# A change to a kernel

A Trainium2 kernel in raw Bass. Each change is traced through the code before it is run; then its result is given, and at the end why.

## The inputs

The reference program's inputs, by name, type and shape:

~~~text
x: float32 [50000, 160]
src: int32 [25000]
dst: int32 [25000]
edge_attr_4: float32 [25000, 4]
edge_attr_64: float32 [25000, 64]
node_vec1: float32 [50000, 1]
L0_gnn_Wm_ss: float32 [64, 64]
L0_gnn_Wm_vv: float32 [32, 64]
L0_gnn_Wm_sv: float32 [64, 32]
L0_gnn_Wm_vs: float32 [32, 32]
L0_gnn_Lm_s: float32 [64, 64]
L0_gnn_Lm_v: float32 [32, 32]
L0_gnn_Wu_ss: float32 [64, 64, 64]
L0_gnn_Wu_vv: float32 [32, 32, 64]
L0_gnn_Wu_sv: float32 [64, 32, 32]
L0_gnn_Wu_vs: float32 [32, 64, 32]
L0_gnn_Lu_s: float32 [64, 64]
L0_gnn_Lu_v: float32 [32, 32]
L1_gnn_lin1_ws: float32 [64, 64]
L1_gnn_lin1_wv: float32 [32, 32]
L1_gnn_fc_w1: float32 [64, 64]
L1_gnn_fc_w2: float32 [64, 224]
L1_gnn_sc_ws: float32 [64, 96]
L1_gnn_sc_wv: float32 [32, 32]
L1_gnn_lin2_ws: float32 [96, 96]
L1_gnn_lin2_wv: float32 [128, 32]
~~~

## The kernel

This version passes the check below. Parts that the changes do not touch are left out, as marked.

~~~python
from contextlib import ExitStack
import concourse.bass as bass
from concourse import mybir
import math
P = 125
NP = 128
F32 = mybir.dt.float32
I32 = mybir.dt.int32
ALU = mybir.AluOpType
ACT = mybir.ActivationFunctionType
AX = mybir.AxisListType
S0, V0, D = 64, 32, 160
VD = 3 * V0
# ... lines 14 to 65 left out
def stage_weights(nc, T, W, sem, NT, DR):
    with ExitStack() as ctx, nc.Block() as block:
        loaded, cleared, scaled, eye_added, sel_made, turned, turn_copied, attr_stored, sums_laid = (sem("w_" + n) for n in (
            "loaded", "cleared", "scaled", "eye", "sel_made", "turned", "turn_copied", "attr_stored", "sums_laid"))
# ... lines 70 to 192 left out
        def _(dve):
# ... lines 194 to 202 left out
            dve.wait_ge(scaled, len(scales) + len(moves))
# ... lines 204 to 209 left out
        def _(act):
# ... lines 211 to 214 left out
            for out, ap, c in moves:
                nc.scalar.mul(out, ap, c).then_inc(scaled, 1)
            act.wait_ge(turned, 1)
            for k, (t, n) in enumerate(blocks):
                at = slice(k % 4 * P, (k % 4 + 1) * P)
                nc.scalar.copy(attr[k // 4][0:4 * n, at], ps_attr[k // 4][0:4 * n, at]).then_inc(turn_copied, 1)
            act.wait_ge(turned, 2)
            nc.scalar.copy(T["sum_x"][:, :, :].rearrange("p k w -> p (k w)"), ps_sum[:, 0:64])
            nc.scalar.copy(T["sum_a"][:, :, :].rearrange("p k w -> p (k w)"), ps_sum[:, 64:192]).then_inc(sums_laid, 1)
            act.wait_ge(sums_laid, 1)
            for ap, c in scales:
                nc.scalar.mul(ap, ap, c).then_inc(scaled, 1)
            act.wait_ge(scaled, len(scales) + len(moves))
def stage_nodes0(nc, T, W, sem, N, NT, DR):
# ... lines 229 to 232 left out
    with ExitStack() as ctx:
# ... lines 234 to 266 left out
        with nc.Block() as block:
# ... lines 268 to 308 left out
            def _(dve):
# ... lines 310 to 321 left out
                def scales(turn, b):
# ... lines 323 to 326 left out
                    nc.vector.scalar_tensor_tensor(shift[b][:, :], mv[b][:, :, 0], -1.0, rstd[b][:, :], ALU.mult,
                                                   ALU.mult).then_inc(shift_done, 1)
# ... lines 329 to 353 left out
                in_turns(dve, NRP, CB, (scales, 2, NCH), (stats, 3, NCH), (compare, 0, NRP), (add, 0, NCH), (repeats, -1, NRP))
                dve.wait_ge(rep_done, NRP)
                target = same[0][:, :, :].rearrange("p k q -> p (k q)")[:, 0:2 * NT]
                toward = hit[0][:, :, :].rearrange("p k q -> p (k q)")[:, 0:2 * NT]
                flat = "p k t -> p (k t)"
                nc.vector.tensor_copy(target, T["idx"][:, :, :].rearrange(flat)).then_inc(target_done, 1)
                dve.wait_ge(target_done, 1)
                nc.vector.tensor_scalar(toward, target, -1.0, T["spare"][:, 0:1], ALU.mult, ALU.add).then_inc(target_done, 1)
                dve.wait_ge(target_done, 2)
                nc.vector.tensor_tensor(toward, toward, rep[:, :, :].rearrange(flat), ALU.mult).then_inc(target_done, 1)
                dve.wait_ge(target_done, 3)
                nc.vector.tensor_tensor(T["put"][:, :, :].rearrange(flat), toward, target, ALU.add).then_inc(target_done, 1)
                dve.wait_ge(target_done, 4)
            @block.gpsimd
            def _(pool):
                def mask(turn, b):
                    c = CB * turn + b
                    pool.wait_ge(compared, c + 1)
                    wait_for(pool, rep_done, c - 2, NRP)
                    nc.gpsimd.tensor_tensor(hit[b % 3][:, :, :], same[b % 3][:, :, :], bcast(T["earlier"][:, :], 1, 2 * TPC),
                                            ALU.mult).then_inc(masked, 1)
                def copy_ends(turn, b):
                    c = CB * turn + b
                    pool.wait_ge(h_done, c + 1)
                    wait_for(pool, hT_made, 2 * (c - 1), 2 * NCH)
                    waits_alone(pool, T)
                    nc.gpsimd.tensor_copy(ends[b % 2][:, :, :], ht[b][:, :, 2 * S0:D]).then_inc(ends_copied, 1)
                in_turns(pool, NRP, CB, (mask, 0, NRP), (copy_ends, 2, NCH))
            @block.scalar
            def _(act):
                def root(turn, b):
                    c = CB * turn + b
                    act.wait_ge(var_done, c + 1)
                    if reused(turn):
                        act.wait_ge(rstd_done, c - CB + 1)
                    nc.scalar.activation(std[b][:, :], mv[b][:, :, 1], ACT.Sqrt, bias=T["eps"][:, 0:1]).then_inc(std_done, 1)
                def relu(turn, b):
                    c = CB * turn + b
                    act.wait_ge(shift_done, c + 1)
                    act.wait_ge(h_stored[b], 16 * turn)
                    for r in range(RPC):
                        ins = nc.scalar.activation(ht[b][:, r, :], xt[b][:, r, :], ACT.Relu,
                                                   bias=shift[b][:, r:r + 1], scale=rstd[b][:, r:r + 1])
                    ins.then_inc(h_done, 1)
                def copy(turn, b, h):
                    c = CB * turn + b
                    act.wait_ge(hT_made, 2 * c + h + 1)
                    wait_for(act, lin_made, 4 * (c - 2) + 2 * h + 2, 4 * NCH)
                    nc.scalar.copy(hT[b % 2][h][:, :], ps_h[h][:, 0:4 * NP])
                    nc.scalar.copy(hT_end[b % 2][h][:, :], ps_e[h][:, 0:NP]).then_inc(hT_copied, 1)
                in_turns(act, NCH, CB, (lambda turn, b: copy(turn, b, 0), 1, NCH), (relu, 2, NCH),
                         (lambda turn, b: copy(turn, b, 1), 1, NCH), (root, 3, NCH))
            @block.tensor
            def _(pe):
                def turn_h(turn, b, h):
                    c = CB * turn + b
                    pe.wait_ge(h_done, c + 1)
                    wait_for(pe, hT_copied, 2 * (c - 1) + h + 1, 2 * NCH)
                    for r in range(4):
                        nc.tensor.transpose(ps_h[h][:, r * NP:(r + 1) * NP], ht[b][:, 4 * h + r, 0:2 * S0],
                                            T["ident"][:, :])
                    pe.wait_ge(ends_copied, c + 1)
                    nc.tensor.transpose(ps_e[h][:, 0:NP], ends[b % 2][:, 4 * h:4 * h + 4, :].rearrange("p r d -> p (r d)"),
                                        T["ident"][:, :]).then_inc(hT_made, 1)
                def linear(turn, b, h):
                    c = CB * turn + b
                    pe.wait_ge(hT_copied, 2 * c + h + 1)
                    for q in (2 * h, 2 * h + 1):
                        wait_for(pe, base_added, 4 * (c - 1) + q + 1, 4 * NCH)
                        for r in range(2):
                            m = (2 * q + r) % 4 * NP
                            nc.tensor.matmul(ps_o[q][0:NP, r * D:(r + 1) * D], hT[b % 2][h][:, m:m + NP],
                                             T["w_lin"][:, :], start=(r == 0), stop=False)
                        ends = slice(q % 2 * 2 * VE, (q % 2 + 1) * 2 * VE)
                        nc.tensor.matmul(ps_o[q][0:NP, 0:2 * D].rearrange("p (r d) -> p r d", r=2)[:, :, S0:D],
                                         hT_end[b % 2][h][ends, :],
                                         T["w_lin_end"][ends, :].rearrange("p (r d) -> p r d", r=2),
                                         start=False, stop=True).then_inc(lin_made, 1)
                in_turns(pe, NCH, CB, (lambda turn, b: turn_h(turn, b, 0), 1, NCH), (lambda turn, b: linear(turn, b, 0), 0, NCH),
                         (lambda turn, b: turn_h(turn, b, 1), 1, NCH), (lambda turn, b: linear(turn, b, 1), 0, NCH))
def stage_edges0(nc, T, W, sem, N, NT, DR):
    NG = NT // TPG
    GE = TPG * P
    SS, VV = "PPPPDDDDDDDDDDDD", "PDPPDPPDPPDP"
    BOTH = SS + VV
    OF = {e: [q for q, x in enumerate(BOTH) if x == e] for e in "DP"}
    NS = {e: SS.count(e) for e in "DP"}
    NB = {"D": 4, "P": 4}
    LEAD = {"out": -1, "turn": 1, "msg": 1}
    OUT_AFTER = {2: 0, 4: 1, 7: 2, 9: 3}
    TURN_AFTER = {10: 0, 11: 1, 12: 2, 13: 3}
    MSG_AT, P1_USED_AT, P2_AT, ADD_AT = 1, 2, 3, 4
    VV_AT = {0: (0, 1), 1: (2,), 2: (3, 4), 3: (5,), 4: (6, 7), 5: (8,), 6: (9, 10), 7: (11,)}
    RING = [("out", 0), ("out", 1), ("out", 2), ("out", 3), ("turn", 0), ("turn", 1), ("turn", 2), ("turn", 3), ("msg", 0)]
    def ring_at(c, kind, k):
        if isinstance(c, int):
            s, at = c - LEAD[kind], RING.index((kind, k))
            exists = lambda step, part: 0 <= step + LEAD[part[0]] < NG
            return sum(exists(step, part) for step in range(-2, s) for part in RING) + sum(
                exists(s, part) for part in RING[:at])
        first = 1 + LEAD[kind]
        return c * len(RING) + (ring_at(first, kind, k) - first * len(RING))
    def ring_bank(c, b, kind, k):
        if isinstance(c, int):
            return ring_at(c, kind, k) % 2
        return ring_at(2 + b, kind, k) % 2
    def vector_bank(c, b, rest):
        return (ring_bank(c, b, "msg", 0) + 1 - rest) % 2
    ZW = N * AGW // NP // NT
    ag_v = [DR[n][0:N, :].rearrange("n d -> (n d)").rearrange("(p f) -> p f", p=NP) for n in ("agg", "agg_odd")]
    MOST = 1 << 20
    with ExitStack() as ctx:
        def sb(name, shape, dt=F32):
            return ctx.enter_context(nc.sbuf_tensor(name, shape, dt))
        def pb(name):
            return ctx.enter_context(nc.psum_tensor(name, [128, 512], F32))
        rows = [sb(f"e0_rows{b}", [P, TPG, 2, D]) for b in range(2)]
        vec, twin = sb("e0_vec", [P, TPG, 2, VD]), sb("e0_twin", [P, TPG, 2, S0])
        sT = [sb(f"e0_sT{b}", [2 * S0, GE]) for b in range(2)]
        xT_v, aT_v = sb("e0_xT_v", [VD, GE]), sb("e0_aT_v", [VD, GE])
        hT_s, hT_v = sb("e0_hT_s", [2 * S0, GE]), sb("e0_hT_v", [VD, GE])
        far_v, dir_v, turn_v = sb("e0_far_v", [VD, GE]), sb("e0_dir_v", [VD, GE]), sb("e0_turn_v", [VD, GE])
        dist, dirs = sb("e0_dist", [2 * S0, GE]), sb("e0_dirs", [VD, GE])
        x_s, a_s = sb("e0_x_s", [128, 4, GE]), sb("e0_a_s", [128, 8, GE])
        x_v, a_v = sb("e0_x_v", [128, 3, 2, GE]), sb("e0_a_v", [128, 3, 4, GE])
        duo = {e: [sb(f"e0_duo{e}{k}", [128, 2, GE]) for k in range(NB[e])] for e in "DP"}
        prod = [sb(f"e0_prod{k}", [128, 3, GE]) for k in range(3)]
        sums, uT_v = sb("e0_sums", [128, GE]), sb("e0_uT_v", [VD, GE])
        upd, total = sb("e0_upd", [P, TPG, D]), sb("e0_total", [P, TPG, X1W])
        src_rows, same = sb("e0_src_rows", [NP, TPG, P], I32), sb("e0_same", [P, TPG, P])
        ends = [sb(f"e0_ends{b}", [P, 2, TPG], I32) for b in range(2)]
        put = sb("e0_put", [P, TPG], I32)
        zero = sb("e0_zero", [NP, ZW])
        ps_ring = [pb(f"e0_ps_ring{k}") for k in range(2)]
        ps_y = [pb(f"e0_ps_y{k}") for k in range(4)]
        ps_u, ps_r = pb("e0_ps_u"), pb("e0_ps_r")
        gathered = [sem(f"e0_gathered{b}") for b in range(2)]
        (rows_loaded, attr_loaded, ends_copied, put_copied, vec_copied, ring_made, ring_freed, scaled, p1_made, p1_used,
         p2_made, msg_made, made_d, made_p, duo_summed, y_made, y_used, y_summed, u_copied, r_copied, same_made, added,
         zeroed, agg_cleared, stored, scalar_spread, vector_spread) = (
            sem("e0_" + n) for n in (
                "rows_loaded", "attr_loaded", "ends_copied", "put_copied", "vec_copied", "ring_made", "ring_freed", "scaled",
                "p1_made", "p1_used", "p2_made", "msg_made", "made_d", "made_p", "duo_summed", "y_made", "y_used", "y_summed",
                "u_copied", "r_copied", "same_made", "added", "zeroed", "agg_cleared", "stored",
                "scalar_spread", "vector_spread"))
        made = {"D": made_d, "P": made_p}
        def pipeline(eng, step):
            def steps(turn, b):
                def group(lead):
                    c = 2 * turn + b + lead
                    if isinstance(c, int) and not 0 <= c < NG:
                        return None
                    return c, (b + lead) % 2
                step(group(-1), group(0), group(1), group(2))
            for s in range(-2, 4):
                steps(s // 2, s % 2)
            with eng.Fori(2, NG // 2 - 1) as turn:
                steps(turn, 0)
                steps(turn, 1)
            for s in range(NG - 2, NG + 1):
                steps(s // 2, s % 2)
        def duo_buffer(eng, c, q):
            e = BOTH[q]
            n = OF[e].index(q)
            same_buffer = [k for k in range(len(OF[e])) if k % NB[e] == n % NB[e]]
            if n >= NB[e]:
                wait_for(eng, duo_summed, c * len(BOTH) + OF[e][n - NB[e]] + 1, MOST)
# ... lines 521 to 523 left out
        with nc.Block() as block:
            @block.sync
            def _(sp):
                def attributes(c, b):
                    wait_for(sp, p1_used, c, NG)
                    at = bass.ds(c * GE, GE)
                    for i in range(3):
                        sp.dma_start(dirs[i * V0:(i + 1) * V0, :],
                                     DR["ea_t"][i, at].partition_broadcast(V0)).then_inc(attr_loaded, 16)
                    sp.dma_start(dist[:, :], DR["ea_t"][3, at].partition_broadcast(2 * S0)).then_inc(attr_loaded, 16)
                def rows_of(c, b):
                    wait_for(sp, same_made, c, NG)
                    sp.dma_start(src_rows[:, :, :].rearrange("p t q -> p (t q)"),
                                 W["src_rows"][bass.ds(c * GE, GE)].partition_broadcast(NP)).then_inc(rows_loaded, 16)
# ... lines 538 to 541 left out
                def store_x(c, b):
                    sp.wait_ge(ring_freed, ring_at(c, "turn", 1) + 1)
# ... lines 544 to 548 left out
                    sp.dma_start(DR["x_s"][b], sT[b][0:S0, :]).then_inc(stored, 16)
                    sp.dma_start(DR["x_v"][b], xT_v[:, :]).then_inc(stored, 16)
# ... lines 551 to 559 left out
                def store_a_s(c, b):
                    sp.wait_ge(ring_freed, ring_at(c, "msg", 0) + 1)
                    waits_alone(sp, T)
                    sp.dma_start(DR["a_s"][b], sT[b][S0:2 * S0, :]).then_inc(stored, 16)
# ... lines 564 to 614 left out
            def _(pool):
                def indices(c, b):
                    wait_for(pool, ring_made, ring_at(c - 2, "turn", 3) + 1 if not isinstance(c, int) or c >= 2 else 0, MOST)
                    wait_for(pool, vec_copied, c - 1, NG)
                    waits_alone(pool, T)
                    nc.gpsimd.tensor_copy(ends[b][:, :, :], T["idx"][:, :, bass.ds(c * TPG, TPG)]).then_inc(ends_copied, 1)
                    pool.wait_ge(ends_copied, c + 1)
                    waits_alone(pool, T)
                def gather(c, b, j):
                    pool.indirect_dma_start(rows[b][:, j, 0, :], None, DR["h0"],
                                            bass.IndirectOffsetOnAxis(ends[b][:, 0, j:j + 1], 0)).then_inc(gathered[b], 16)
                    pool.indirect_dma_start(rows[b][:, j, 1, :], None, DR["h0"],
                                            bass.IndirectOffsetOnAxis(ends[b][:, 1, j:j + 1], 0)).then_inc(gathered[b], 16)
                def pairs_scalar(c, b, q):
                    if OF["P"][0] == q:
                        pool.wait_ge(scalar_spread, 192 * (c + 1))
                    out = duo_buffer(pool, c, q)
                    k, m = q // 4, q % 4
                    nc.gpsimd.tensor_tensor(out[:, :, :], bcast(x_s[:, k, :], 1, 2), a_s[:, 2 * m:2 * m + 2, :],
                                            ALU.mult).then_inc(made_p, 1)
                def pairs_vector(c, b, q):
                    if OF["P"][NS["P"]] == len(SS) + q:
                        pool.wait_ge(vector_spread, 288 * (c + 1))
                    out = duo_buffer(pool, c, len(SS) + q)
                    i, k, m = q // 4, q % 4 // 2, q % 2
                    nc.gpsimd.tensor_tensor(out[:, :, :], bcast(x_v[:, i, k, :], 1, 2), a_v[:, i, 2 * m:2 * m + 2, :],
                                            ALU.mult).then_inc(made_p, 1)
                def targets(c, b):
                    wait_for(pool, added, 16 * TPG * c, MOST)
                    waits_alone(pool, T)
                    nc.gpsimd.tensor_copy(put[:, :], T["put"][:, 0, bass.ds(c * TPG, TPG)]).then_inc(put_copied, 1)
                    pool.wait_ge(put_copied, c + 1)
                def scatter(c, b, j):
                    pool.wait_ge(ring_freed, ring_at(c, "out", 2 + j // 2) + 1)
                    wait_for(pool, added, 16 * (TPG * c + j), MOST)
                    waits_alone(pool, T)
                    pool.indirect_dma_start(DR["x1"], bass.IndirectOffsetOnAxis(put[:, j:j + 1], 0),
                                            total[:, j, :], None, compute_op=ALU.add).then_inc(added, 16)
                def step(o, c, n, n2):
                    if n2:
                        indices(*n2)
                        for j in range(TPG):
                            gather(*n2, j)
                    if o:
                        targets(*o)
                        scatter(*o, 0)
                    j = 0
                    for q in range(len(VV)):
                        if VV[q] == "P":
                            if c:
                                pairs_vector(*c, q)
                            j += 1
                            if o and j in (2, 4, 6):
                                scatter(*o, j // 2)
                    for q in range(len(SS)):
                        if n and SS[q] == "P":
                            pairs_scalar(*n, q)
                nc.gpsimd.memset(total[:, :, :], 0.0).then_inc(zeroed, 1)
                pool.wait_ge(zeroed, 2)
                pipeline(pool, step)
                pool.wait_ge(added, 16 * NT)
            @block.vector
            def _(dve):
                def compare(c, b):
                    dve.wait_ge(rows_loaded, 16 * (c + 1))
                    mine = T["idx"][:, 0, bass.ds(c * TPG, TPG)]
                    nc.vector.tensor_tensor(same[:, :, :], src_rows[0:P, :, :], bcast(mine, 2, P),
                                            ALU.is_equal).then_inc(same_made, 1)
                def pairs_scalar(c, b, q):
                    if OF["D"][0] == q:
                        dve.wait_ge(scalar_spread, 192 * (c + 1))
                    out = duo_buffer(dve, c, q)
                    k, m = q // 4, q % 4
                    nc.vector.tensor_tensor(out[:, :, :], bcast(x_s[:, k, :], 1, 2), a_s[:, 2 * m:2 * m + 2, :],
                                            ALU.mult).then_inc(made_d, 1)
                def pairs_vector(c, b, q):
                    if OF["D"][NS["D"]] == len(SS) + q:
                        dve.wait_ge(vector_spread, 288 * (c + 1))
                    out = duo_buffer(dve, c, len(SS) + q)
                    i, k, m = q // 4, q % 4 // 2, q % 2
# ... lines 695 to 706 stand in the diff
                def add_message(c, b):
                    dve.wait_ge(p2_made, c + 1)
                    nc.vector.tensor_tensor(aT_v[:, :], ps_ring[vector_bank(c, b, 1)][0:VD, 0:GE], turn_v[:, :], ALU.add).then_inc(msg_made, 1)
                def weigh(c, b, y):
                    dve.wait_ge(y_made, 16 * c + y + 1)
                    wait_for(dve, y_summed, 16 * c + max(0, y - 2), MOST)
                    a, w = y // 2, ps_y[y % 4][:, 0:GE]
                    by = a_v[:, :, a // 2, :] if y % 2 == 0 else x_v[:, :, a // 4, :]
                    nc.vector.tensor_tensor(prod[y % 3][:, :, :], bcast(w, 1, 3), by, ALU.mult).then_inc(y_used, 1)
                def step(o, c, n, n2):
                    if o:
                        compare(*o)
                    if c:
                        for q in range(len(SS)):
                            if SS[q] == "D":
                                pairs_scalar(*c, q)
                    if n:
                        scale(*n)
                    for a in range(8):
                        for q in VV_AT.get(a, ()):
                            if c and VV[q] == "D":
                                pairs_vector(*c, q)
                        if n and a == P1_USED_AT:
                            turn_message(*n)
                        if n and a == ADD_AT:
                            add_message(*n)
                        if c:
                            weigh(*c, 2 * a)
                            weigh(*c, 2 * a + 1)
                nc.vector.memset(zero[:, :], 0.0).then_inc(zeroed, 1)
                pipeline(dve, step)
            @block.scalar
            def _(act):
                def made_in(c, b, kind, k):
                    act.wait_ge(ring_made, ring_at(c, kind, k) + 1)
                    return ps_ring[ring_bank(c, b, kind, k)]
                def order_vec(c, b):
                    act.wait_ge(gathered[b], 64 * (c + 2 - b))
                    nc.scalar.copy(twin[:, :, :, :], bcast(rows[b][:, :, 1, 0:S0], 2, 2))
                    nc.scalar.copy(vec[:, :, :, :].rearrange("p t k (i u) -> p (t k) i u", i=3),
                                   rows[b][:, :, :, S0:D].rearrange("p t k (u i) -> p (t k) i u", i=3)).then_inc(vec_copied, 1)
                def copy_turned(c, b, k):
# ... lines 749 to 756 stand in the diff
                def copy_sums(c, b):
                    act.wait_ge(duo_summed, (c + 1) * len(BOTH))
                    nc.scalar.copy(sums[:, :], ps_u[:, 0:GE]).then_inc(u_copied, 1)
                def copy_vector_sums(c, b):
                    act.wait_ge(y_summed, 16 * (c + 1))
                    nc.scalar.copy(uT_v[:, :], ps_r[0:VD, 0:GE]).then_inc(r_copied, 1)
                def copy_out(c, b, k):
                    x = made_in(c, b, "out", k)
                    h = slice(k % 2 * 2, k % 2 * 2 + 2)
                    if k >= 2:
                        wait_for(act, added, 16 * (TPG * (c - 1) + 2 * (k - 1)), MOST)
                    out = upd[:, h, :] if k < 2 else total[:, h, 0:D]
                    nc.scalar.copy(out, x[0:P, 0:2 * D].rearrange("p (t d) -> p t d", t=2)).then_inc(ring_freed, 1)
                def step(o, c, n, n2):
                    if o:
                        copy_vector_sums(*o)
                    for q in range(len(SS)):
                        if q in OUT_AFTER and o:
                            copy_out(*o, OUT_AFTER[q])
                        if q == 8 and n:
                            order_vec(*n)
                        if q in TURN_AFTER and n:
                            copy_turned(*n, TURN_AFTER[q])
                    if n:
                        copy_message(*n)
                    if c:
                        copy_sums(*c)
                act.wait_ge(zeroed, 2)
                pipeline(act, step)
            @block.tensor
            def _(pe):
                eye = T["ident"][0:P, 0:P]
                def free_in(c, b, kind, k):
                    wait_for(pe, ring_freed, ring_at(c, kind, k) - 1, MOST)
                    return ps_ring[ring_bank(c, b, kind, k)]
                def sum_duo(c, b, q):
                    e = BOTH[q]
                    if q == 0:
                        wait_for(pe, u_copied, c, NG)
                    pe.wait_ge(made[e], c * len(OF[e]) + OF[e].index(q) + 1)
                    x = duo[e][OF[e].index(q) % NB[e]]
                    if q < len(SS):
                        first = 2 * q
                    else:
                        v = q - len(SS)
                        first = 32 + 4 * (v % 4 // 2) + 2 * (v % 2)
                    for n in range(2):
                        half = slice(n * S0, (n + 1) * S0)
                        ins = nc.tensor.matmul(ps_u[half, 0:GE], T["w_pair"][:, first + n, :], x[:, n, :],
                                               start=(q == 0), stop=(q == len(BOTH) - 1))
                    ins.then_inc(duo_summed, 1)
                def turn(c, b, k):
                    if k == 0:
                        pe.wait_ge(vec_copied, c + 1)
                    if k < 2:
                        wait_for(pe, (p1_used, msg_made)[k], c, NG)
                    x = free_in(c, b, "turn", k)
                    waits_alone(pe, T)
                    for j in range(TPG):
                        if k % 2:
                            ins = nc.tensor.transpose(x[0:VD, j * P:(j + 1) * P], vec[:, j, k // 2, :], eye)
                        elif k:
                            ins = nc.tensor.transpose(x[0:2 * S0, j * P:(j + 1) * P],
                                                      twin[:, j, :, :].rearrange("p k u -> p (k u)"), eye)
                        else:
                            ins = nc.tensor.transpose(x[0:S0, j * P:(j + 1) * P], rows[b][:, j, 0, 0:S0], eye)
                    ins.then_inc(ring_made, 1)
                def message(c, b):
                    pe.wait_ge(scaled, c + 1)
                    x = free_in(c, b, "msg", 0)
                    waits_alone(pe, T)
                    ws, wv = T["w_msg_s"], T["w_msg_v"]
                    nc.tensor.matmul(x[S0:2 * S0, 0:GE], ws[:, 0:S0], hT_s[:, :], start=True, stop=False)
                    nc.tensor.matmul(x[S0:2 * S0, 0:GE], wv[:, 0:S0], dir_v[:, :], start=False, stop=True).then_inc(ring_made, 1)
                    pe.wait_ge(ring_freed, ring_at(c, "msg", 0))
                    nc.tensor.matmul(ps_ring[vector_bank(c, b, 0)][0:VD, 0:GE], ws[0:S0, S0:S0 + VD], hT_s[0:S0, :], start=True,
                                     stop=True).then_inc(p1_made, 1)
                def message_rest(c, b):
                    pe.wait_ge(p1_used, c + 1)
                    pe.wait_ge(ring_freed, ring_at(c, "msg", 0) + 1)
                    x, wv = ps_ring[vector_bank(c, b, 1)], T["w_msg_v"]
                    nc.tensor.matmul(x[0:VD, 0:GE], wv[:, S0:S0 + VD], far_v[:, :], start=True, stop=False)
                    nc.tensor.matmul(x[0:VD, 0:GE], wv[:, S0 + VD:S0 + 2 * VD], hT_v[:, :], start=False,
                                     stop=True).then_inc(p2_made, 1)
                def vector_weights(c, b, a):
                    wait_for(pe, y_used, 16 * c + 2 * a - 2, MOST)
                    for y, part in ((2 * a, slice(0, S0)), (2 * a + 1, slice(S0, 2 * S0))):
                        nc.tensor.matmul(ps_y[y % 4][:, 0:GE], T["w_vec"][part, a, :], sT[b][part, :], start=True,
                                         stop=True).then_inc(y_made, 1)
                def sum_vector(c, b, y):
# ... lines 847 to 851 left out
                    for i in range(3):
                        ins = nc.tensor.matmul(ps_r[32 * i:32 * i + 32, 0:GE], w, prod[y % 3][:, i, :], start=(y == 0),
                                               stop=(y == 15))
                    ins.then_inc(y_summed, 1)
                def out_rows(c, b, k):
# ... lines 857 to 866 left out
                    ins.then_inc(ring_made, 1)
                def sum_tiles(c, b, k):
                    if k == 2:
                        pe.wait_ge(same_made, c + 1)
                    pe.wait_ge(ring_freed, ring_at(c, "out", k - 2) + 1)
# ... lines 872 to 875 left out
                    ins.then_inc(ring_made, 1)
                def step(o, c, n, n2):
                    for q in range(len(SS)):
# ... lines 879 to 889 left out
                    for a in range(8):
                        if c and a < 7:
                            vector_weights(*c, a + 1)
                        for q in VV_AT.get(a, ()):
                            if c:
                                sum_duo(*c, len(SS) + q)
# ... lines 896 to 906 left out
def stage_edges1(nc, T, W, sem, NT, DR):
    NGR = NT // TPG
    es_v = W["edge_attr_64"].rearrange("(p t) c -> p (t c)", p=P)
    with ExitStack() as ctx:
# ... lines 911 to 929 left out
        hT_s = sb("e1_hT_s", [2 * S0, 2 * P])
        hT_v = sb("e1_hT_v", [VD, TPG * P])
# ... lines 932 to 964 left out
        with nc.Block() as block:
# ... lines 966 to 1009 left out
            def _(dve):
# ... lines 1011 to 1021 left out
                def scales(turn, b):
# ... lines 1023 to 1026 left out
                    nc.vector.scalar_tensor_tensor(shift[b][:, :], mv[b][:, :, 0], -1.0, rstd[b][:, :], ALU.mult,
                                                   ALU.mult).then_inc(shift_done, 1)
                def attributes(turn, b):
# ... lines 1030 to 1032 left out
                    nc.vector.tensor_tensor(ea[b][:, :, 0:4], att, a.broadcast_to([P, TPG, 4]), ALU.mult)
                    nc.vector.tensor_tensor(ea[b][:, :, 4:6], att[:, :, 1:3], a.broadcast_to([P, TPG, 2]),
                                            ALU.mult).then_inc(ea_done, 1)
# ... lines 1036 to 1043 left out
                def silu(turn, b):
# ... lines 1045 to 1047 left out
                    nc.vector.tensor_tensor(hid[:, :], ps_hid[:, 0:2 * P], sig[:, :], ALU.mult).then_inc(silu_done, 1)
                def messages(turn, b):
# ... lines 1050 to 1059 left out
                    tt(ws[:, :, :, :], f[:, :, 0:128].rearrange("p t (k c) -> p t k c", k=2),
                       bcast(hs[b][:, :, :], 2, 2), ALU.mult).then_inc(mid_step, 1)
                    tt(w3e[:, :, :], f[:, :, 128:160], e0.broadcast_to([P, TPG, V0]), ALU.mult).then_inc(mid_step, 1)
                    tt(dots[:, :, :, :], v[:, :, 0:3, :], bcast(e1, 3, V0), ALU.mult).then_inc(mid_step, 1)
                    tt(cr1[:, :, :, :], v[:, :, 1:4, :], bcast(ea[b][:, :, 3:6], 3, V0), ALU.mult).then_inc(mid_step, 1)
                    tt(cr2[:, :, :, :], v[:, :, 2:5, :], bcast(ea[b][:, :, 2:5], 3, V0), ALU.mult).then_inc(mid_step, 1)
                    dve.wait_ge(mid_step, MID * g + 1)
                    tt(mid_s[:, :, 0:64], ws[:, :, 0, :], e0.broadcast_to([P, TPG, 64]), ALU.mult).then_inc(mid_step, 1)
                    tt(mid_v[:, :, :, 0:64], bcast(ws[:, :, 1, :], 2, 3), bcast(e1, 3, 64), ALU.mult).then_inc(mid_step, 1)
                    dve.wait_ge(mid_step, MID * g + 5)
                    tt(mid_v[:, :, :, 64:96], v[:, :, 0:3, :], bcast(w3e[:, :, :], 2, 3), ALU.mult).then_inc(mid_step, 1)
# ... lines 1071 to 1075 left out
                    tt(mid_v[:, :, :, 96:128], cr1[:, :, :, :], bcast(f[:, :, 192:224], 2, 3), ALU.mult).then_inc(mid_step, 1)
                    tt(mid_s[:, :, 64:96], dot[:, :, :], f[:, :, 160:192], ALU.mult).then_inc(mid_done, 1)
                in_turns(dve, NGR, GB, (scales, 3, NGR), (attributes, 3, NGR), (stats, 4, NGR), (compare, 1, NGR), (messages, 0, NGR), (silu, 2, NGR))
            @block.scalar
            def _(act):
# ... lines 1081 to 1103 left out
                def copy_es(turn, b):
# ... lines 1105 to 1107 left out
                    nc.scalar.copy(esT[:, :], ps_esT[:, 0:2 * P]).then_inc(es_copied, 1)
# ... lines 1109 to 1113 left out
                def copy_h1(turn, b):
# ... lines 1115 to 1117 left out
                    nc.scalar.copy(hT_s[:, :], ps_hT_s[:, 0:2 * P])
                    nc.scalar.copy(hT_v[:, :], ps_hT_v[0:VD, 0:TPG * P]).then_inc(h1_copied, 1)
                def copy_products(turn, b):
# ... lines 1121 to 1124 left out
                    for k in range(2):
                        ins = nc.scalar.copy(fc[b][:, k:TPG:2, :],
# ... lines 1127 to 1129 left out
                    for k in range(2):
                        o = ps_lin[k][0:P, 0:2 * D].rearrange("p (t c) -> p t c", t=2)
                        t2 = slice(k, TPG, 2)
                        nc.scalar.copy(hs[b][:, t2, :], o[:, :, 0:S0])
                        nc.scalar.copy(hv[b][:, t2, 0:3, :], o[:, :, S0:D].rearrange("p t (i c) -> p t i c", i=3))
                        ins = nc.scalar.copy(hv[b][:, t2, 3:5, :],
                                             o[:, :, S0:S0 + 64].rearrange("p t (i c) -> p t i c", i=2))
                    ins.then_inc(lin_copied, 1)
                def copy_sums(turn, b):
# ... lines 1139 to 1141 left out
                    nc.scalar.copy(mT_s[:, :], ps_mid_s[0:96, 0:TPG * P])
                    for i in range(3):
                        ins = nc.scalar.copy(mT_v[:, i, :], ps_mid_v[i][:, 0:TPG * P])
                    ins.then_inc(sums_copied, 1)
                def copy_total(turn, b):
# ... lines 1147 to 1151 left out
                    for k in range(2):
                        ins = nc.scalar.copy(total[b][:, 2 * k:2 * k + 2, :],
# ... lines 1154 to 1158 left out
            def _(pe):
# ... lines 1160 to 1191 left out
                def products(turn, b):
# ... lines 1193 to 1202 left out
                    for j in range(TPG):
                        half, cols = half_of(j)
                        o, at = ps_lin[j % 2], j // 2 * D
                        nc.tensor.matmul(o[0:P, at:at + S0], hT_s[half, cols], T["w_in_s"][half, :], start=True, stop=True)
                    for j in range(TPG):
                        o, at = ps_lin[j % 2], j // 2 * D
                        ins = nc.tensor.matmul(o[0:P, at + S0:at + D], hT_v[:, j * P:(j + 1) * P], T["w_in_v"][:, :],
# ... lines 1210 to 1240 left out
def stage_nodes1(nc, T, W, sem, N, DR, out):
# ... lines 1242 to 1244 left out
    with ExitStack() as ctx:
# ... lines 1246 to 1272 left out
        with nc.Block() as block:
# ... lines 1274 to 1297 left out
            def _(dve):
# ... lines 1299 to 1309 left out
                def scales(turn, b):
# ... lines 1311 to 1314 left out
                    for r in range(DVE_ROWS, RPC):
                        ins = nc.vector.tensor_scalar(shift[b][:, r:r + 1], mv[b][:, r, 0:1], rstd[b][:, r:r + 1], -1.0,
                                                      ALU.mult, ALU.mult)
                    ins.then_inc(shift_done, 1)
                def normalise(turn, b):
# ... lines 1320 to 1322 left out
                    for r in range(DVE_ROWS):
                        ins = nc.vector.tensor_scalar(ht[b][:, r, :], xt[b][:, r, 0:D], mv[b][:, r, 0:1],
                                                      rstd[b][:, r:r + 1], ALU.subtract, ALU.mult)
# ... lines 1326 to 1335 left out
                def apply_gate(turn, b):
                    c = CB * turn + b
                    dve.wait_ge(gate_done, c + 1)
                    nc.vector.tensor_tensor(ht[b][:, :, 0:64], pre[b][:, :, 0:64], gate[:, :, 0:64], ALU.mult)
                    nc.vector.tensor_tensor(ht[b][:, :, 64:160].rearrange("p r (w i) -> p r w i", i=3),
                                            pre[b][:, :, 96:192].rearrange("p r (i w) -> p r w i", i=3),
                                            bcast(gate[:, :, 64:96], 3, 3), ALU.mult).then_inc(gated, 1)
# ... lines 1343 to 1345 left out
            def _(pool):
                def scale(turn, b):
                    c = CB * turn + b
                    pool.wait_ge(pre_added, 4 * (c + 1))
                    nc.gpsimd.tensor_tensor(pre[b][:, :, :], pre[b][:, :, :],
                                            xt[b][:, :, D:D + 1].broadcast_to([NP, RPC, AGW]), ALU.mult).then_inc(pre_scaled, 1)
# ... lines 1352 to 1365 left out
            def _(act):
# ... lines 1367 to 1380 left out
                def copy(turn, b, h):
                    c = CB * turn + b
                    act.wait_ge(hT_made, 2 * c + h + 1)
                    wait_for(act, sc_made, 4 * (c - 2) + 2 * h + 2, 4 * NCH)
                    nc.scalar.activation(hT[b % 2][h][:, :], ps_h[h][:, 0:4 * NP], ACT.Relu)
                    nc.scalar.activation(hT_end[b % 2][h][:, :], ps_e[h][:, 0:NP], ACT.Relu).then_inc(hT_copied, 1)
# ... lines 1387 to 1391 left out
                in_turns(act, NCH, CB, (lambda turn, b: copy(turn, b, 0), 1, NCH), (sigmoid, -1, NCH),
                         (lambda turn, b: copy(turn, b, 1), 1, NCH), (relu, 2, NCH), (root, 3, NCH))
# ... lines 1394 to 1482 left out
~~~

## The check

Each version is built for the chip and then run in the instruction-level simulator with its race detector on. The run must end, and the outputs must be finite and agree with the reference within bounds. A version can fail by a data race, a semaphore race, a deadlock, NaN or inf, wrong values, a read of memory that it has not written, or a refusal by the build. The simulator fills memory that was never written with NaN and refuses most reads of bytes that still belong to an earlier tile.

## Change 1, to the kernel above

~~~diff
--- before.py
+++ after.py
@@ -695,12 +695,13 @@
                     nc.vector.tensor_tensor(out[:, :, :], bcast(x_v[:, i, k, :], 1, 2), a_v[:, i, 2 * m:2 * m + 2, :],
                                             ALU.mult).then_inc(made_d, 1)
                 def scale(c, b):
+                    turned_s, turned_v = (ps_ring[ring_bank(c, b, "turn", k)] for k in (2, 3))
+                    dve.wait_ge(attr_loaded, 64 * (c + 1))
+                    dve.wait_ge(ring_freed, ring_at(c, "turn", 2) + 1)
+                    nc.vector.tensor_tensor(hT_s[S0:2 * S0, :], turned_s[S0:2 * S0, 0:GE], dist[S0:2 * S0, :], ALU.mult)
                     dve.wait_ge(ring_freed, ring_at(c, "turn", 3) + 1)
-                    dve.wait_ge(attr_loaded, 64 * (c + 1))
-                    far_s = hT_s[S0:2 * S0, :]
-                    nc.vector.tensor_tensor(far_s, far_s, dist[S0:2 * S0, :], ALU.mult)
-                    nc.vector.tensor_tensor(far_v[:, :], hT_v[:, :], dist[0:VD, :], ALU.mult)
-                    nc.vector.tensor_tensor(dir_v[:, :], hT_v[:, :], dirs[:, :], ALU.mult).then_inc(scaled, 1)
+                    nc.vector.tensor_tensor(far_v[:, :], turned_v[0:VD, 0:GE], dist[0:VD, :], ALU.mult)
+                    nc.vector.tensor_tensor(dir_v[:, :], turned_v[0:VD, 0:GE], dirs[:, :], ALU.mult).then_inc(scaled, 1)
                 def turn_message(c, b):
                     dve.wait_ge(p1_made, c + 1)
                     nc.vector.tensor_tensor(turn_v[:, :], ps_ring[vector_bank(c, b, 0)][0:VD, 0:GE], dirs[:, :], ALU.mult).then_inc(p1_used, 1)
@@ -749,8 +750,8 @@
                     x = made_in(c, b, "turn", k)
                     if k == 0:
                         wait_for(act, y_made, 16 * (c - 1), MOST)
-                    out = (sT[b][0:S0, :], xT_v[:, :], hT_s[:, :], hT_v[:, :])[k]
-                    nc.scalar.copy(out, x[0:(S0, VD, 2 * S0, VD)[k], 0:GE]).then_inc(ring_freed, 1)
+                    out = (sT[b][0:S0, :], xT_v[:, :], hT_s[0:S0, :], hT_v[:, :])[k]
+                    nc.scalar.copy(out, x[0:(VD if k % 2 else S0), 0:GE]).then_inc(ring_freed, 1)
                 def copy_message(c, b):
                     x = made_in(c, b, "msg", 0)
                     nc.scalar.copy(sT[b][S0:2 * S0, :], x[S0:2 * S0, 0:GE]).then_inc(ring_freed, 1)
~~~

### Trace

**1. Hunks in order.**
- `scale`: binds `turned_s`, `turned_v` to the `ps_ring` banks of "turn" 2 and 3. It waits `attr_loaded`, then `ring_freed` for turn 2, and makes `hT_s[64:128]` from PSUM. It then waits `ring_freed` for turn 3 and makes `far_v`, `dir_v` from PSUM. `scaled` is still incremented by the third product.
- `copy_turned`: for k=2 the output shrinks to `hT_s[0:64]`, and the source rows become `VD if k % 2 else S0`.

**2. Shapes and legality.** The k=0 copy has 64 rows to 64 rows, k=1 has 96, k=2 has 64 and k=3 has 96, so each source matches its output. GE is TPG·125. The twin transpose writes `x[0:2 * S0, j * P:(j + 1) * P]`, so PSUM rows 64..127 are written over all GE columns: `twin` holds two copies of 64. The k=3 transpose writes rows 0..95, which `turned_v[0:VD, 0:GE]` reads. Each new product has one PSUM and one SBUF input, F32, with an SBUF output. The Trainium skill's PSUM page allows at most one PSUM tensor input for a VectorE instruction, and that is kept. Start partitions are 64/64/64, then 0/0/0. Nothing here has two SBUF tensor inputs, so the hang over different start quadrants cannot begin at these instructions.

**3. Ring positions by hand.** For c=0 (step -1) only turns and msg exist: turn 0..3 at 0..3, msg at 4. DVE waits 3, then 4; the banks are 0 and 1, with msg in bank 0. For c=1 (step 0), turns are at 5..8 and msg at 9; DVE waits 8 and 9, on banks 1 and 0. For c=2 (step 1), four "out" tiles come first at 10..13, turns are at 14..17 and msg at 18. For c=5 in the loop, turn 2 is at 5·9 + (16 - 18) = 43; counting directly gives 10 + 27 + 6 = 43. The dynamic bank uses `ring_at(2 + b, ...)`; with b the parity of c and nine tiles per step, the parity agrees. At c=NG-1 the integer form lies on the same line. `made_in` and `free_in` use the same function, so DVE addresses the bank that PE filled.

**4. Can PE overwrite turn 2 while DVE reads it?** The ACT copy has already incremented `ring_freed`, which formerly meant that nobody needed the bank. The next ring tile is turn 3, in the other bank. The next tile in turn 2's bank is msg, and `message` begins with `pe.wait_ge(scaled, c + 1)`. For c=0, PE needs `scaled` 1 before writing position 4. The `scaled` increment sits on the third product, and ACT/DVE are strict FIFO by the Trainium skill's tensor-engine page. The first product therefore precedes it. That wait also guards the msg tile from the new read.

**5. Can PE overwrite turn 3?** Its bank is next used by p1: `vector_bank(c, b, 0)` is msg bank + 1, so bank 1 for c=0. The p1 matmul follows the same `scaled` wait in `message`. The ring tile after msg in this bank (position 5 for c=0, or the next step's "out" 0 in the middle) has a `free_in` threshold of only 4, already met by the ACT copy. Does it run ahead of the DVE read? Ring numbering puts msg before it: a threshold of `ring_at(msg) + 1` in `made_in` and an increment on msg make sense only with msg issued first. PE has then passed `scaled`. The PE step's own lines are partly left out, but no printed `ring_made` or `ring_freed` threshold fits another order.

**6. Bank conflicts with ACT.** DVE reads turn 2's bank only after ACT's turn 2 copy has completed. ACT may meanwhile copy turn 3, and PE may write turn 3, both in the other bank. DVE reads turn 3's bank after ACT's turn 3 copy. ACT's next ring access is msg through `made_in`, which needs PE's msg and hence `scaled`. So no two engines share a bank during the new reads. `ps_y`, `ps_u` and `ps_r` are other banks.

**7. Write into `hT_s[64:128]` against PE's read for the previous group.** Before, ACT's full copy was first to overwrite these rows. Now DVE is. For c=1, `ring_freed` >= 8 requires ACT's turn 2 copy, hence `ring_made` for position 7. That transpose follows the c=0 msg and p1 matmuls on PE, and the tensor-engine page states that matmuls complete in program order. The old readers are finished. No other printed writer touches the upper half now, so the two engines write disjoint partitions.

**8. `far_v` and `dir_v`.** `dir_v` is last read by `message(c-1)`, covered as in step 7. `far_v` is read in `message_rest(c-1)`. Turn 1 on PE waits `msg_made` >= c, which needs `p2_made`, incremented by the matmul after the one reading `far_v`. DVE also executes `add_message(c-1)` itself after waiting `p2_made`. Either path covers the overwrite.

**9. Does PE still see ACT's parts of the operands?** `hT_s[0:64]` is copied before `ring_freed` for turn 2, and DVE waits for that before `scaled`. `hT_v`, read in `message_rest`, is no longer read by DVE at all. Was its ordering lost with the read? The line `dve.wait_ge(ring_freed, ring_at(c, "turn", 3) + 1)` stays ahead of `scaled`, so PE's wait still carries it. The next ACT overwrite of `hT_v` needs `ring_made` for turn 3 of the next group, behind PE's `message_rest` through the `msg_made` wait.

**10. Attributes.** `attr_loaded` reaches 64·(c+1) with all four loads of the group, 16 each, so `dist` and `dirs` are both complete. The wait moved first, ahead of every product. Reloading waits `p1_used`, which follows the new reads on DVE.

**11. Deadlock or semaphore race?** The set of conditions before `scaled` is the old one plus turn 2's threshold, which is one below turn 3's threshold. No DVE work stood between the old waits, so swapping them adds no cycle. `ring_freed` is incremented only by ACT in the printed lines, in ring order; DVE's two thresholds rise (3 and 4, 8 and 9, 43+1 and 44+1).

**12. Neighbours on DVE.** The removed in-place product was the only reader of the unscaled upper half. The three new products do not read each other's outputs, so no same-engine read-after-write is introduced. Following `turn_message` reads p1's bank after `p1_made`, as before.

**13. Weighing.** The riskiest new access is DVE reading ring banks that `ring_freed` already calls free. `pe.wait_ge(scaled, c + 1)` in `message` closes it for msg, p1 and all later ring tiles; the alternating bank closes turn 3 against turn 2. Shapes, values and initialisation agree. The remaining doubt is the PE step order in the left-out lines. The forecast is a pass.

Verdict before the run: it passes the check (chance of passing: 93 in 100).

### Result

The version passed the check. It also gave the right result on a Trainium2 chip.

## Why change 1 passed

A near version failed with a data race:

~~~text
PsumBankConflict: PSUM bank conflict (core 0): Activation READ(e0_ps_ring1) and the earlier DVE READ(e0_ps_ring1) both use PSUM bank 1, partitions 0-31, and nothing orders them: the earlier instruction is DVE instruction #1299 and engine Activation is only synchronized with DVE instructions through #1296.
Prior Instruction I-4693 : DVE TensorTensor out=[dt.float32@e0_dir_v_set:[[500, 96], [1, 500]]] in=[dt.float32@e0_ps_ring1_set:[[512, 96], [1, 500]], dt.float32@e0_dirs_set:[[500, 96], [1, 500]]] op=AluOpType.mult  update:S[e0_scaled]++1
[cut]
~~~

From that version to this one:

~~~diff
--- before.py
+++ after.py
@@ -435,5 +435,5 @@
     NG = NT // TPG
     GE = TPG * P
-    SS, VV = "PPPPDDDDDDDDDDDD", "PPDPPDPPDPPD"
+    SS, VV = "PPPPDDDDDDDDDDDD", "PDPPDPPDPPDP"
     BOTH = SS + VV
     OF = {e: [q for q, x in enumerate(BOTH) if x == e] for e in "DP"}
@@ -698,7 +698,7 @@
                     turned_s, turned_v = (ps_ring[ring_bank(c, b, "turn", k)] for k in (2, 3))
                     dve.wait_ge(attr_loaded, 64 * (c + 1))
-                    dve.wait_ge(ring_made, ring_at(c, "turn", 2) + 1)
+                    dve.wait_ge(ring_freed, ring_at(c, "turn", 2) + 1)
                     nc.vector.tensor_tensor(hT_s[S0:2 * S0, :], turned_s[S0:2 * S0, 0:GE], dist[S0:2 * S0, :], ALU.mult)
-                    dve.wait_ge(ring_made, ring_at(c, "turn", 3) + 1)
+                    dve.wait_ge(ring_freed, ring_at(c, "turn", 3) + 1)
                     nc.vector.tensor_tensor(far_v[:, :], turned_v[0:VD, 0:GE], dist[0:VD, :], ALU.mult)
                     nc.vector.tensor_tensor(dir_v[:, :], turned_v[0:VD, 0:GE], dirs[:, :], ALU.mult).then_inc(scaled, 1)
~~~

The place where this could most easily break is a ring bank read by two engines. `scale` now reads turns 2 and 3 from `ps_ring` on DVE, while `copy_turned` reads the same tiles on ACT. The passing version orders them with `dve.wait_ge(ring_freed, ring_at(c, "turn", 2) + 1)` and the same wait for turn 3. The increment sits on ACT's copy itself, so DVE reads after ACT.

The near version waited on `ring_made` there, and the same PE increment also releases `made_in` on ACT. Its message names a DVE product into `e0_dir_v` reading `e0_ps_ring1` and an Activation read of that bank, with nothing ordering them. The Activation instruction is not printed; likely it is the turn 3 copy. The rule comes from the message and the PSUM page: two engines may not access one bank and quadrant at once, two reads included. The `VV` hunk only moves products between engines.

The other risk is PE reusing a bank that ACT has already marked freed. `pe.wait_ge(scaled, c + 1)` in `message` stands before msg and p1, and `scaled` is incremented by the last of the three products.

The trace in hindsight. The forecast was right. Step 6 decided it: DVE reads each bank only after ACT's copy, which is exactly what the near version lacked; steps 4 and 5 add the guard against PE. Recounted: turns at 2 and 3 for c=0, 7 and 8 for c=1, 16 and 17 for c=2, and 43 for turn 2 at c=5; the waits 3, 4, 8, 9 and the `free_in` threshold 4 for position 5 also hold. Step 5 inferred PE's issue order, since the body of its `step` is partly left out; the simulator pass and the right result on the chip support that order for this program.

To carry over. When a second engine starts reading a PSUM tile that another engine copies out, check that its wait is on the copy's completion and not only on the matmul's, since two engines' reads of one bank and quadrant also conflict. Then check that the tile's next writer waits for the new reader, because the old "freed" count does not include it.
